# A change to a kernel

A Trainium2 kernel in raw Bass. Each change is traced through the code before it is run; then its result is given, and at the end why.

## The inputs

From the reference program:

~~~python
kernel_name = 'mk_gnn_resnorm_d2_gnn_r8_74b7f2'
~~~

The reference program's inputs, by name, type and shape:

~~~text
x: float32 [12500, 128]
src: int32 [400000]
dst: int32 [400000]
edge_attr_64: float32 [400000, 64]
L0_gnn_W1: float32 [128, 192]
L0_gnn_b1: float32 [128]
L0_gnn_W2: float32 [128, 128]
L0_gnn_b2: float32 [128]
L0_gnn_Wih: float32 [384, 128]
L0_gnn_bih: float32 [384]
L0_gnn_Whh: float32 [384, 128]
L0_gnn_bhh: float32 [384]
L1_gnn_weight: float32 [128, 128]
L1_gnn_root_weight: float32 [128, 128]
L1_gnn_bias: float32 [128]
~~~

## The kernel

This version passes the check below. Parts that the changes do not touch are left out, as marked.

~~~python
from contextlib import ExitStack
import concourse.bass as bass
from concourse import mybir
fp32 = mybir.dt.float32
fp16 = mybir.dt.float16
int32 = mybir.dt.int32
ALU = mybir.AluOpType
ACT = mybir.ActivationFunctionType
AX = mybir.AxisListType
NODES, EDGES, D, DE = 12500, 400000, 128, 64
P = 128
TILES = EDGES // P
BT = 5
BLOCKS = TILES // BT
BE = BT * P
SEGW = 32
GN = 4
GPB = NODES // GN // BLOCKS
GROUPS = GPB * BLOCKS
CH = 32
LO = 392
NP = CH * LO
GP = NP // GN
W = NP // P
GR = P // GN
STEP = 32
KT = 2
KS = P // STEP
KW = EDGES // STEP
KP = 8
KC = (KW + KS + KP) // KP
KWP = KC * KP
NOEDGE = 16383
SAMP = 100
SR = KW // SAMP
SCALE = 2048.0
WB = 7
NB = W // WB
AW = 14
AL = W // AW
SJ, SM = 4, LO // 4
EPS = 1e-5
UN = 4
PEEL = 5
LATE = 2
ROUNDS = (BLOCKS - PEEL) // UN
assert PEEL + ROUNDS * UN == BLOCKS and GROUPS * GN == NODES and W * P == NP and NB * WB == W and AL * AW == W
assert KWP >= KW + KS and SR * SAMP == KW
class Place:
    def __init__(self, nc, ctx, phase=""):
        self.nc, self.ctx, self.prefix = nc, ctx, phase + "_" if phase else ""
    def sb(self, name, shape, dt=fp32):
        return self.ctx.enter_context(self.nc.sbuf_tensor(self.prefix + name, shape, dt))
    def ps(self, name, cols=512):
        return self.ctx.enter_context(self.nc.psum_tensor(self.prefix + name, [P, cols], fp32))
    def sem(self, name):
        return self.ctx.enter_context(self.nc.semaphore(self.prefix + name))
    def sems(self, name, n):
        return [self.sem(f"{name}{k}") for k in range(n)]
class Shared:
    pass
def reach(eng, sem, value):
    if not isinstance(value, int) or value > 0:
        eng.wait_ge(sem, value)
class Step:
    def __init__(self, i, c, un=UN):
        self.i, self.c, self.un = i, c, un
    def times(self, n, plus=0):
        return self.i * (n * self.un) + (n * self.c + plus)
    def turn(self, ring, n, back=0):
        return self.i * (n * (self.un // ring)) + n * (self.c // ring + 1 - back)
    def back(self, n):
        return Step(self.i, self.c - n, self.un)
def edge_loop(eng, body, opening=None):
    for c in range(PEEL):
        if opening:
# ... lines 77 to 83 left out
def wide(ap, n):
    return ap.unsqueeze(2).broadcast_to([ap.shape[0], ap.shape[1], n])
def tall(ap, m):
    return ap.unsqueeze(1).broadcast_to([ap.shape[0], m, ap.shape[1]])
def prologue(nc, h):
    NT = WB
    TC = NT * P
    NC = NP // TC
    halves_of = [(0, 4), (4, NT)]
    with ExitStack() as ctx:
# ... lines 94 to 103 left out
        before, less, prev = m.sb("before", [W, P]), m.sb("less", [W, P]), m.sb("prev", [W, 1])
# ... lines 105 to 130 left out
        def _(sp):
            sp.dma_start(w1a[:], h.w1aT).then_inc(w_in, 16)
            sp.dma_start(b1b[:], h.b1.partition_broadcast(P)).then_inc(w_in, 16)
            for k in range(NC):
                if k >= 2:
                    sp.wait_ge(y_ready, 2 * (k - 1))
                sp.dma_start(xt[k % 2][:], h.xT[:, k * TC:(k + 1) * TC]).then_inc(xt_in[k % 2], 16)
                if k >= 1:
                    sp.wait_ge(y_out, 2 * k)
                    sp.dma_start(h.y_rows[k - 1], ysb[(k - 1) % 2][:]).then_inc(y_stored[(k - 1) % 2], 16)
            sp.wait_ge(y_out, 2 * NC)
            sp.dma_start(h.y_rows[NC - 1], ysb[(NC - 1) % 2][:]).then_inc(y_stored[(NC - 1) % 2], 16)
            for kept, given in h.weights:
                sp.dma_start(kept, given).then_inc(kept_in, 16)
            sp.wait_ge(kept_in, 16 * len(h.weights))
            sp.wait_ge(y_stored[0], 16 * ((NC + 1) // 2))
            sp.wait_ge(y_stored[1], 16 * (NC // 2))
        @block.scalar
        def _(act):
            act.dma_start(samp[:], h.samples).then_inc(samples_in, 16)
            act.dma_start(dcol, h.dst_col).then_inc(dst_col_in, 16)
            act.dma_start(dbase[:], h.dst_first.partition_broadcast(P)).then_inc(dst_col_in, 16)
            for k in range(KP):
                if k >= 2:
                    act.wait_ge(key1_ready, k - 1)
                    act.wait_ge(key2_ready, k - 1)
                act.dma_start(src_in[k % 2], h.src_keys[:, k * KC:(k + 1) * KC]).then_inc(keys_in[k % 2], 16)
                act.dma_start(dst_in[k % 2], h.dst_keys[:, k * KC:(k + 1) * KC]).then_inc(keys_in[k % 2], 16)
                if k >= 1:
                    act.wait_ge(lo_ready, k)
                    nc.scalar.copy(h.key2[:, (k - 1) * KC:k * KC], src_in[(k - 1) % 2]).then_inc(key2_ready, 1)
            act.wait_ge(lo_ready, KP)
            nc.scalar.copy(h.key2[:, (KP - 1) * KC:], src_in[(KP - 1) % 2]).then_inc(key2_ready, 1)
            act.wait_ge(zeroed, 1)
            for k in range(2):
                act.dma_start(h.A[k][:, GROUPS * LO:], zero[0:P // 2, :]).then_inc(pad_stored, 16)
            act.wait_ge(first_ready, 1)
            act.dma_start(h.first_of, first[:]).then_inc(first_stored, 16)
            act.wait_ge(first_stored, 16)
            act.wait_ge(pad_stored, 32)
        @block.gpsimd
        def _(pool):
            def iota(out, pattern):
                return nc.gpsimd.iota(out, pattern=pattern, base=0, channel_multiplier=0,
                                      allow_small_or_imprecise_dtypes=True)
            iota(h.iota_lo[:], [[1, LO]]).then_inc(iotas, 1)
            iota(h.iota_key[:], [[1, CH], [CH, GN]]).then_inc(iotas, 1)
            nc.gpsimd.memset(h.ones[:], 1.0).then_inc(masks, 1)
            nc.gpsimd.memset(h.ident[:], 0.0).then_inc(masks, 1)
            nc.gpsimd.memset(upper[:], 1.0).then_inc(masks, 1)
            nc.gpsimd.memset(zrow[:], 0.0).then_inc(masks, 1)
            nc.gpsimd.memset(h.ones16[:], 1.0).then_inc(masks, 1)
            nc.gpsimd.memset(h.rowsum[:, GROUPS:], 0.0).then_inc(masks, 1)
            pool.wait_ge(masks, 6)
            nc.gpsimd.affine_select(out=h.ident[:], in_=h.ident[:], compare_op=ALU.not_equal, fill=1.0, base=0,
                                    pattern=[[-1, P]], channel_multiplier=1).then_inc(masks, 1)
            nc.gpsimd.affine_select(out=upper[:], in_=upper[:], compare_op=ALU.is_gt, fill=0.0, base=0,
                                    pattern=[[1, W]], channel_multiplier=-1).then_inc(masks, 1)
            nc.gpsimd.memset(zero[:], 0.0).then_inc(zeroed, 1)
            pool.wait_ge(key1_ready, KP)
            pool.wait_ge(key2_ready, KP)
            pool.wait_ge(seg, 1)
            nc.gpsimd.memset(h.agg[:], 0.0).then_inc(cleared, 1)
            pool.wait_ge(cleared, 1)
        @block.vector
        def _(dve):
            V = nc.vector
# ... lines 198 to 220 left out
            def first_windows():
# ... lines 222 to 232 left out
                dve.wait_ge(scan, 5)
                V.tensor_scalar(first[:], less[:, ::GN], 0.0, None, ALU.max).then_inc(first_ready, 1)
            def keys(k):
                dve.wait_ge(keys_in[k % 2], 32 * (k // 2 + 1))
# ... lines 237 to 244 left out
            def y_copy(k):
                if k >= 2:
                    dve.wait_ge(y_stored[k % 2], 16 * (k // 2))
                for n, (lo, hi) in enumerate(halves_of):
                    dve.wait_ge(y_ready, 2 * k + n + 1)
                    V.tensor_tensor(ysb[k % 2][:, lo:hi, :],
                                    psy[(2 * k + n) % 4][:, 0:(hi - lo) * D].rearrange("p (j d) -> p j d", d=D),
                                    tall(b1b[:], hi - lo), ALU.add).then_inc(y_out, 1)
# ... lines 253 to 264 left out
        def _(pe):
            pe.wait_ge(w_in, 32)
            for k in range(NC):
                pe.wait_ge(xt_in[k % 2], 16 * (k // 2 + 1))
                for n, (lo, hi) in enumerate(halves_of):
                    reach(pe, y_out, 2 * k + n - 3)
                    for j in range(lo, hi):
                        last = nc.tensor.matmul(psy[(2 * k + n) % 4][:, (j - lo) * D:(j - lo + 1) * D],
                                                xt[k % 2][:, j::NT], w1a[:], start=True, stop=True)
                    last.then_inc(y_ready, 1)
                if k == 1:
                    pe.wait_ge(onehots, 2)
                    for t in range(SAMP):
                        last = nc.tensor.matmul(psh[0:W, 0:P], oh_hi[:, t, :], oh_lo[:, t, :],
                                                start=(t == 0), stop=(t == SAMP - 1))
                    last.then_inc(counted, 1)
                if k == 3:
                    pe.wait_ge(masks, 8)
                    pe.wait_ge(scan, 2)
                    nc.tensor.matmul(psp[0:W, 0:1], upper[:], cum[:, P - 1:P], start=True,
                                     stop=True).then_inc(prev_ready, 1)
def edges(nc, h):
    with ExitStack() as ctx:
# ... lines 288 to 309 left out
        def _(sp):
            def load_idx(s):
                if s.c >= 4:
                    sp.wait_ge(gathered[s.c % 4], s.turn(4, 16 * BT, 1))
                sp.dma_start(idx[s.c % 4][:], h.src_idx[bass.ds(s.times(1), 1)]).then_inc(idx_in[s.c % 4], 16)
            def body(s):
                load_idx(s.back(-1))
                reach(sp, e_done, s.times(BT, -BT))
                sp.dma_start(ea[s.c % 2][0:DE], h.ea_blocks[bass.ds(s.times(1), 1)]).then_inc(ea_in[s.c % 2], 16)
            def places_of(s, n, turn):
                reach(sp, places_read, turn)
                sp.dma_start(places[:, 0:GPB * n], h.first_group[:, bass.ds(s.times(GPB), GPB * n)]
                             ).then_inc(places_in, 16)
                late = 0 if s.c < LATE else LATE
                sp.dma_start(places[:, GPB * UN:GPB * UN + n], h.dst_first[:, bass.ds(s.times(1, -late), n)]
                             ).then_inc(places_in, 16)
            load_idx(Step(0, 0))
            edge_loop(sp, body, places_of)
            sp.wait_ge(idx_in[BLOCKS % 4], 16 * (BLOCKS // 4 + 1))
            reach(sp, places_read, PEEL + ROUNDS)
            sp.dma_start(places[:, 0:LATE], h.dst_first[:, BLOCKS - LATE:BLOCKS]).then_inc(places_in, 16)
        @block.gpsimd
        def _(pool):
            def body(s):
                pool.wait_ge(idx_in[s.c % 4], s.turn(4, 16))
                reach(pool, sum_done, s.times(1, -3))
                pool.sem_inc(own_step, 1)
                for t in range(BT):
                    nc.gpsimd.indirect_dma_start(
                        out=yg[s.c % 4][:, t, :], out_offset=None, in_=h.y,
                        in_offset=bass.IndirectOffsetOnAxis(ap=idx[s.c % 4][:, t:t + 1], axis=0)
                    ).then_inc(gathered[s.c % 4], 16)
            edge_loop(pool, body)
        @block.scalar
        def _(act):
            def store_a(s):
                act.wait_ge(a_out, s.times(GPB, GPB))
                for k in range(2):
                    act.dma_start(h.A[k][:, bass.ds(s.times(GPB * LO), GPB * LO)],
                                  a_sb[s.c % 2][k * P // 2:(k + 1) * P // 2].rearrange("p g l -> p (g l)")
                                  ).then_inc(a_stored[s.c % 2], 16)
            def body(s):
                if s.c >= 2:
                    act.wait_ge(a_stored[s.c % 2], s.turn(2, 32, 1))
                for j in range(GPB):
                    act.wait_ge(a_done, s.times(GPB, j + 1))
                    with nc.allow_low_precision("whole numbers up to 256"):
                        nc.scalar.activation(a_sb[s.c % 2][:, j, :], psa[(s.c + j) % 2][:, 0:LO], ACT.Copy,
                                             accum_out=h.rowsum[:, bass.ds(s.times(GPB, j), 1)]).then_inc(a_out, 1)
                    if j == 1 and s.c >= 1:
                        store_a(s.back(1))
                act.wait_ge(sum_done, s.times(1, 1))
                reach(act, seg_done, s.times(1, -1))
                nc.scalar.activation(hid[s.c % 2][:], pse[s.c % 2][:, 0:BE].rearrange("p (t d) -> p t d", d=D),
                                     ACT.Relu).then_inc(relu_done, 1)
            edge_loop(act, body)
            store_a(Step(0, BLOCKS - 1))
            act.wait_ge(a_stored[0], 32 * ((BLOCKS + 1) // 2))
            act.wait_ge(a_stored[1], 32 * (BLOCKS // 2))
        @block.vector
        def _(dve):
            V = nc.vector
            regs = [dve.alloc_register(f"place{k}") for k in range((GPB + 1) * UN)]
            group_at, seg_at = [], []
            def read_places(s, n, turn):
                dve.wait_ge(places_in, turn * 32 + 32)
                dve.sem_inc(own_step, 1)
                dve.load(regs[0:GPB * n], places[0:1, 0:GPB * n])
                dve.load(regs[GPB * UN:GPB * UN + n], places[0:1, GPB * UN:GPB * UN + n]).then_inc(places_read, 1)
                group_at[:] = [dve.snap(r, min_val=0, max_val=KW - 1) for r in regs[0:GPB * n]]
                seg_at[:] = [dve.snap(r, min_val=0, max_val=NODES - 1) for r in regs[GPB * UN:GPB * UN + n]]
            def add_segment(s, at):
                dve.wait_ge(seg_done, s.times(1, 1))
                reach(dve, agg_done, s.times(1))
                V.tensor_tensor(h.agg[:, bass.ds(at, SEGW)], h.agg[:, bass.ds(at, SEGW)],
                                pss[s.c % 2][:, 0:SEGW], ALU.add).then_inc(agg_done, 1)
            def body(s):
                k = (s.c - PEEL) % UN if s.c >= PEEL else 0
                dve.wait_ge(blk_key_ready, s.times(1, 1))
                for j in range(GPB):
                    u = group_at[GPB * k + j]
                    slot = s.c % 2 * GPB + j
                    reach(dve, a_done, s.times(GPB, j + 1 - 2 * GPB))
                    V.scalar_tensor_tensor(row1[slot][:], wide(h.key1[:, bass.DynSlice(u, KT, KS)], P), float(-P * j),
                                           tall(blk_key[s.c % 2][:], KT), ALU.add, ALU.is_equal)
                    for t in range(KT):
                        last = V.tensor_scalar(col1[slot][:, t, :], h.iota_lo[:], h.key2[:, bass.ds(u + KS * t, 1)],
                                               None, ALU.is_equal)
                    last.then_inc(hot_ready, 1)
                    if j == 1 and s.c >= LATE:
                        add_segment(s.back(LATE), seg_at[k])
                V.tensor_scalar(blk_key[(s.c + 1) % 2][:], blk_key[s.c % 2][:], float(GPB * P), None,
                                ALU.add).then_inc(blk_key_ready, 1)
                reach(dve, seg_done, s.times(1, -1))
                V.tensor_tensor(seg1[s.c % 2][:], wide(h.seg_key[:, bass.ds(s.times(BT), BT)], SEGW),
                                tall(h.iota_lo[:, 0:SEGW], BT), ALU.is_equal).then_inc(seg1_ready, 1)
            V.tensor_copy(blk_key[0][:], h.iota_key[:]).then_inc(blk_key_ready, 1)
            for k in range(2):
                V.memset(ea[k][DE:P], 0.0).then_inc(ea_zeroed, 1)
            V.memset(h.w1b[DE:P], 0.0).then_inc(ea_zeroed, 1)
            edge_loop(dve, body, read_places)
            dve.wait_ge(places_in, 32 * (PEEL + ROUNDS) + 16)
            dve.load(regs[0:LATE], places[0:1, 0:LATE])
            for k in range(LATE):
                add_segment(Step(0, BLOCKS - LATE + k), dve.snap(regs[k], min_val=0, max_val=NODES - 1))
        @block.tensor
        def _(pe):
            def segment(s):
                pe.wait_ge(relu_done, s.times(1, 1))
                pe.wait_ge(seg1_ready, s.times(1, 1))
                reach(pe, agg_done, s.times(1, -1))
                for t in range(BT):
                    last = nc.tensor.matmul(pss[s.c % 2][:, 0:SEGW], hid[s.c % 2][:, t, :], seg1[s.c % 2][:, t, :],
                                            start=(t == 0), stop=(t == BT - 1))
                last.then_inc(seg_done, 1)
            def body(s):
                pe.wait_ge(ea_in[s.c % 2], s.turn(2, 16))
                reach(pe, relu_done, s.times(1, -1))
                for j in range(GPB):
                    nc.tensor.matmul(pse[s.c % 2][:, j * D:(j + 1) * D], ea[s.c % 2][:, j * P:(j + 1) * P],
                                     h.w1b[:], start=(j % 4 == 0), stop=False).then_inc(e_done, 1)
                    pe.wait_ge(hot_ready, s.times(GPB, j + 1))
                    reach(pe, a_out, s.times(GPB, j - 1))
                    for t in range(KT):
                        last = nc.tensor.matmul(psa[(s.c + j) % 2][:, 0:LO], row1[s.c % 2 * GPB + j][:, t, :],
                                                col1[s.c % 2 * GPB + j][:, t, :],
                                                start=(t == 0), stop=(t == KT - 1))
                    last.then_inc(a_done, 1)
                    if j == 1 and s.c >= 1:
                        segment(s.back(1))
                pe.wait_ge(gathered[s.c % 4], s.turn(4, 16 * BT))
                for lo in range(0, BT, 4):
                    hi = min(lo + 4, BT)
                    last = nc.tensor.matmul(pse[s.c % 2][:, lo * D:hi * D], h.ident[:], yg[s.c % 4][:, lo:hi, :],
                                            start=False, stop=True)
                last.then_inc(sum_done, 1)
            pe.wait_ge(ea_zeroed, 3)
            edge_loop(pe, body)
            segment(Step(0, BLOCKS - 1))
def verdict(nc, h):
    GC = GP // 7
    with ExitStack() as ctx:
        m = Place(nc, ctx, "verdict")
        rows, both = m.sb("rows", [P, 1]), m.sb("both", [P, 1])
        pick, pick16 = m.sb("pick", [P, GN]), m.sb("pick16", [P, GN], fp16)
        dd = m.sb("dd", [GN, GP])
        right = m.sb("right", [1, 1])
        w2, b2 = m.sb("w2", [D, D]), m.sb("b2", [D, 1])
# ... lines 458 to 465 left out
        def _(sp):
            for tile, data in ((w2[:], h.w2), (b2[:], h.b2), (bih[:], h.bih), (bhh[:], h.bhh)):
                sp.dma_start(tile, data).then_inc(given, 16)
            sp.wait_ge(deg_out, 7)
            sp.dma_start(h.deg.rearrange("a (d g) -> (a d) g", d=GN), dd[:]).then_inc(deg_stored, 16)
            sp.wait_ge(sums, 3)
            sp.dma_start(h.bias2[1:2, :], bsum[:]).then_inc(moved, 16)
            sp.wait_ge(deg_stored, 16)
            sp.wait_ge(moved, 16)
        @block.vector
        def _(dve):
            V = nc.vector
            V.tensor_reduce(rows[:], h.rowsum[:], AX.X, ALU.add).then_inc(picked, 1)
            V.tensor_reduce(pick[:], h.ident[:].rearrange("p (h d) -> p d h", d=GN), AX.X, ALU.add).then_inc(picked, 1)
            dve.wait_ge(picked, 2)
            V.tensor_tensor(both[:], rows[:], h.caught[:], ALU.add).then_inc(picked, 1)
            V.tensor_copy(pick16[:], pick[:]).then_inc(picked, 1)
            dve.wait_ge(total, 1)
            V.tensor_scalar(right[:], pst[0:1, 0:1], float(2 * EDGES), None, ALU.is_equal).then_inc(told, 1)
            dve.wait_ge(told, 1)
            V.tensor_copy(h.sorted[:], right[:]).then_inc(told, 1)
            for k in range(7):
                dve.wait_ge(deg_ready, k + 1)
                V.tensor_copy(dd[:, k * GC:(k + 1) * GC], psd[k % 4][0:GN, 0:GC]).then_inc(deg_out, 1)
            dve.wait_ge(made, 2)
            V.tensor_copy(h.wc[:], psw[:, 0:3 * D]).then_inc(kept, 1)
            V.memset(h.bias2[0:1, 3 * D:], 0.0).then_inc(kept, 1)
            V.tensor_copy(h.bias2[0:1, 0:3 * D], psb[0:1, 0:3 * D]).then_inc(kept, 1)
            dve.wait_ge(given, 64)
            V.tensor_copy(bsum[:, 0:D], bih[:, 0:D]).then_inc(sums, 1)
            V.tensor_tensor(bsum[:, D:3 * D], bih[:, D:3 * D], bhh[:, 0:2 * D], ALU.add).then_inc(sums, 1)
            V.tensor_copy(bsum[:, 3 * D:], bhh[:, 2 * D:]).then_inc(sums, 1)
        @block.tensor
        def _(pe):
            pe.wait_ge(picked, 4)
            nc.tensor.matmul(pst[0:1, 0:1], both[:], h.ones[:, 0:1], start=True, stop=True).then_inc(total, 1)
            for k in range(7):
                reach(pe, deg_out, k - 3)
                nc.tensor.matmul(psd[k % 4][0:GN, 0:GC], pick16[:], h.rowsum[:, k * GC:(k + 1) * GC],
                                 start=True, stop=True).then_inc(deg_ready, 1)
            pe.wait_ge(given, 64)
            nc.tensor.matmul(psw[:, 0:3 * D], w2[:], h.wih[:], start=True, stop=True).then_inc(made, 1)
            nc.tensor.matmul(psb[0:1, 0:3 * D], b2[:], h.wih[:], start=True, stop=True).then_inc(made, 1)
def general(nc, h, layer):
    with ExitStack() as ctx:
# ... lines 511 to 513 left out
        idx, to = m.sb("idx", [P, BT], int32), m.sb("to", [P, BT], int32)
# ... lines 515 to 527 left out
        fin = finish_buffers(m) if layer else None
        def unsorted(eng):
            return eng.If(1 - eng.value_load(h.sorted[0:1, 0:1], min_val=0, max_val=1))
        block = ctx.enter_context(nc.Block())
        @block.sync
        def _(sp):
            with unsorted(sp):
                with sp.Fori(0, BLOCKS) as b:
                    sp.wait_ge(blocks_done, b + 1)
                    sp.dma_start(idx[:], (h.dst_idx if layer else h.src_idx)[bass.ds(b, 1)]).then_inc(loaded, 16)
                    sp.dma_start(to[:], (h.src_idx if layer else h.dst_idx)[bass.ds(b, 1)]).then_inc(loaded, 16)
                    if layer == 0:
                        sp.dma_start(ea[0:DE], h.ea_blocks[bass.ds(b, 1)]).then_inc(loaded, 16)
                if layer == 0:
                    sp.wait_ge(deg_row, 1)
                    sp.dma_start(h.deg, row[:]).then_inc(deg_stored, 16)
                    sp.wait_ge(deg_stored, 16)
                else:
                    finish_sync(nc, sp, h, fin)
        @block.gpsimd
        def _(pool):
            with unsorted(pool):
                with pool.Fori(0, BLOCKS) as b:
                    pool.wait_ge(loaded, (b + 1) * (32 if layer else 48))
                    pool.sem_inc(own_step, 1)
                    for t in range(BT):
                        nc.gpsimd.indirect_dma_start(
                            out=got[:, t, :], out_offset=None, in_=h.x1 if layer else h.y,
                            in_offset=bass.IndirectOffsetOnAxis(ap=idx[:, t:t + 1], axis=0)).then_inc(gathered, 16)
        @block.scalar
        def _(act):
            with unsorted(act):
                with act.Fori(0, BLOCKS) as b:
                    act.wait_ge(e_done, b + 1) if layer == 0 else act.wait_ge(gathered, (b + 1) * (16 * BT))
                    nc.scalar.activation(hid[:], pse[:, 0:BE].rearrange("p (t d) -> p t d", d=D) if layer == 0
                                         else got[:], ACT.Copy if layer else ACT.Relu).then_inc(hid_ready, 1)
                if layer:
                    finish_scalar(nc, act, h, fin)
        @block.vector
        def _(dve):
            V = nc.vector
            with unsorted(dve):
                V.memset(h.agg[:], 0.0).then_inc(cleared, 1)
                V.memset(dsum[:], 0.0).then_inc(cleared, 1)
                if layer == 0:
                    V.memset(ea[DE:P], 0.0).then_inc(cleared, 1)
                dve.wait_ge(cleared, 2)
                dve.sem_inc(blocks_done, 1)
                with dve.Fori(0, BLOCKS) as b:
                    dve.wait_ge(loaded, (b + 1) * (32 if layer else 48))
                    V.tensor_copy(key[0][:], to[:]).then_inc(key_ready, 1)
                    dve.wait_ge(hid_ready, b + 1)
                    dve.sem_inc(own_step, 1)
                    with dve.Fori(0, CH // 2) as pair:
                        for k in range(2):
                            dve.wait_ge(key_ready, b * (CH + 1) + pair * 2 + (k + 1))
                            V.tensor_tensor(hot[:], wide(key[k][:], LO), tall(h.iota_lo[:], BT),
                                            ALU.is_equal).then_inc(hot_ready, 1)
                            V.tensor_scalar(key[1 - k][:], key[k][:], -float(LO), None,
                                            ALU.add).then_inc(key_ready, 1)
                            dve.wait_ge(summed, b * CH + pair * 2 + (k + 1))
                            at = bass.ds(pair * (2 * LO) + k * LO, LO)
                            V.tensor_tensor(h.agg[:, at], h.agg[:, at], psf[:, 0:LO], ALU.add).then_inc(added, 1)
                            V.tensor_tensor(dsum[:, at], dsum[:, at], psg[:, 0:LO], ALU.add).then_inc(added, 1)
                            dve.wait_ge(added, b * (2 * CH) + pair * 4 + (2 * k + 2))
                    dve.sem_inc(blocks_done, 1)
                if layer == 0:
                    V.tensor_copy(row[:].rearrange("a (d g) -> a g d", d=GN),
                                  dsum[0:1, :].rearrange("a (g d) -> a g d", d=GN)).then_inc(deg_row, 1)
                else:
                    finish_vector(nc, dve, h, fin,
                                  lambda s: h.agg[:].rearrange("f (l c) -> f c l", c=CH)[:, bass.ds(s, 1), :],
                                  lambda s: dsum[:].rearrange("f (l c) -> f c l", c=CH)[:, bass.ds(s, 1), :], 1.0)
        @block.tensor
        def _(pe):
            with unsorted(pe):
                pe.wait_ge(cleared, 3 if layer == 0 else 2)
                with pe.Fori(0, BLOCKS) as b:
                    if layer == 0:
                        pe.wait_ge(loaded, (b + 1) * 48)
                        pe.wait_ge(gathered, (b + 1) * (16 * BT))
                        for t in range(BT):
                            nc.tensor.matmul(pse[:, t * D:(t + 1) * D], ea[:, t * P:(t + 1) * P], h.w1b[:],
                                             start=True, stop=False)
                            last = nc.tensor.matmul(pse[:, t * D:(t + 1) * D], h.ident[:], got[:, t, :],
                                                    start=False, stop=True)
                        last.then_inc(e_done, 1)
                    pe.wait_ge(hid_ready, b + 1)
                    pe.sem_inc(own_step, 1)
                    with pe.Fori(0, CH) as c:
                        pe.wait_ge(hot_ready, b * CH + c + 1)
                        for t in range(BT):
                            nc.tensor.matmul(psf[:, 0:LO], hid[:, t, :], hot[:, t, :], start=(t == 0),
                                             stop=(t == BT - 1))
                        for t in range(BT):
                            last = nc.tensor.matmul(psg[:, 0:LO], h.ones[:], hot[:, t, :], start=(t == 0),
                                                    stop=(t == BT - 1))
                        last.then_inc(summed, 1)
                if layer:
                    finish_tensor(nc, pe, h, fin)
def batch_loop(eng, body):
    for c in range(2):
        body(Step(0, c, 2))
    with eng.Fori(0, NB // 2 - 1) as i:
        for k in range(2):
            body(Step(i, 2 + k, 2))
def gates(nc, h):
    BC = WB * P
    with ExitStack() as ctx:
        m = Place(nc, ctx, "gates")
        xt = [m.sb(f"gxt{k}", [D, BC]) for k in range(2)]
        xq = [m.sb(f"gxq{k}", [P, WB, D]) for k in range(2)]
        deg2 = [m.sb(f"deg2{k}", [2, BC]) for k in range(2)]
        ag = [m.sb(f"ag{k}", [D, WB, P]) for k in range(2)]
        rz = [m.sb(f"rz{k}", [P, WB, 2 * D]) for k in range(2)]
        tt = [m.sb(f"tt{k}", [P, WB, D]) for k in range(2)]
        nn = [m.sb(f"nn{k}", [P, WB, D]) for k in range(2)]
        df = m.sb("df", [P, WB, D])
        vb = [m.sb(f"vb{k}", [P, WB, D]) for k in range(2)]
        st, mvb = m.sb("st", [P, WB, 6]), m.sb("mvb", [P, WB, 2])
        psn = [m.ps(f"psn{k}") for k in range(7)]
        xt_in, xq_in, deg_in = m.sems("gxt_in", 2), m.sems("gxq_in", 2), m.sems("deg_in", 2)
        ones_set, ag_ready, g_done, rz_ready = m.sem("ones_set"), m.sem("ag_ready"), m.sem("g_done"), m.sem("rz_ready")
        rh_done, t_ready, n_ready = m.sem("rh_done"), m.sem("t_ready"), m.sem("n_ready")
        mix, v_done, stats, v_kept, own_step = m.sem("mix"), m.sem("v_done"), m.sem("stats"), m.sem("v_kept"), m.sem("own_step")
        block = ctx.enter_context(nc.Block())
        @block.sync
        def _(sp):
            sp.wait_ge(ones_set, 2)
            def body(s):
                k = s.c % 2
                reach(sp, t_ready, s.times(WB, -WB))
                sp.dma_start(xt[k][:], h.xT_tiles[:, bass.ds(s.times(BC), BC)]).then_inc(xt_in[k], 16)
                sp.dma_start(deg2[k][0:1, :].rearrange("a (q w) -> a q w", w=WB),
                             h.deg.rearrange("a (q w) -> a q w", w=W)[:, :, bass.ds(s.times(WB), WB)]
                             ).then_inc(deg_in[k], 16)
                reach(sp, v_done, s.times(1, -1))
                sp.dma_start(xq[k][:], h.x_tiles[:, bass.ds(s.times(WB * D), WB * D)]).then_inc(xq_in[k], 16)
            batch_loop(sp, body)
        @block.gpsimd
        def _(pool):
            agg = h.agg[:].rearrange("f (g w d) -> f w d g", w=W, d=GN)
            def body(s):
                reach(pool, g_done, s.times(WB, -WB))
                nc.gpsimd.tensor_copy(ag[s.c % 2][:].rearrange("f w (d g) -> f w d g", d=GN),
                                      agg[:, bass.ds(s.times(WB), WB)]).then_inc(ag_ready, 1)
            batch_loop(pool, body)
        @block.scalar
        def _(act):
            def keep(s):
                act.wait_ge(v_done, s.times(1, 1))
                nc.scalar.copy(h.v[:, bass.ds(s.times(WB), WB), :], vb[s.c % 2][:]).then_inc(v_kept, 1)
            def body(s):
                k = s.c % 2
                reach(act, v_done, s.times(1, -1))
                for w in range(WB):
                    act.wait_ge(g_done, s.times(WB, w + 1))
                    nc.scalar.activation(rz[k][:, w, :], psn[w][:, D:3 * D], ACT.Sigmoid).then_inc(rz_ready, 1)
                    if w == 3 and s.c >= 2:
                        keep(s.back(2))
                act.wait_ge(t_ready, s.times(WB, WB))
                nc.scalar.activation(nn[k][:], tt[k][:], ACT.Tanh).then_inc(n_ready, 1)
            batch_loop(act, body)
            for k in range(2):
                keep(Step(0, NB - 2 + k, 2))
        @block.vector
        def _(dve):
            V = nc.vector
            def blend(s):
                k = s.c % 2
                dve.wait_ge(n_ready, s.times(1, 1))
                dve.wait_ge(xq_in[k], s.turn(2, 16))
                reach(dve, stats, s.times(2 * WB + 1))
                V.tensor_tensor(df[:], xq[k][:], nn[k][:], ALU.subtract).then_inc(mix, 1)
                dve.wait_ge(mix, s.times(3, 1))
                V.tensor_tensor(df[:], df[:], rz[k][:, :, D:], ALU.mult).then_inc(mix, 1)
                V.tensor_tensor(nn[k][:], nn[k][:], xq[k][:], ALU.add).then_inc(mix, 1)
                dve.wait_ge(mix, s.times(3, 3))
                reach(dve, v_kept, s.times(1, -1))
                V.tensor_tensor(vb[k][:], df[:], nn[k][:], ALU.add).then_inc(v_done, 1)
                dve.wait_ge(v_done, s.times(1, 1))
                dve.sem_inc(own_step, 1)
                for w in range(WB):
                    V.bn_stats(st[:, w, :], vb[k][:, w, :]).then_inc(stats, 1)
                dve.wait_ge(stats, s.times(2 * WB + 1, WB))
                dve.sem_inc(own_step, 1)
                for w in range(WB):
                    V.bn_aggr(mvb[:, w, :], st[:, w, :]).then_inc(stats, 1)
                dve.wait_ge(stats, s.times(2 * WB + 1, 2 * WB))
                V.tensor_copy(h.mv[:, bass.ds(s.times(WB), WB), :], mvb[:]).then_inc(stats, 1)
            def body(s):
                k = s.c % 2
                def add_in(w):
                    dve.wait_ge(rh_done, s.times(WB, w + 1))
                    V.tensor_tensor(tt[k][:, w, :], tt[k][:, w, :], psn[w][:, 0:D], ALU.add).then_inc(t_ready, 1)
                reach(dve, n_ready, s.times(1, -1))
                for w in range(WB):
                    dve.wait_ge(rz_ready, s.times(WB, w + 1))
                    V.tensor_tensor(tt[k][:, w, :], rz[k][:, w, 0:D], psn[w][:, 3 * D:], ALU.mult).then_inc(rh_done, 1)
                    if w:
                        add_in(w - 1)
                add_in(WB - 1)
                if s.c >= 1:
                    blend(s.back(1))
            for k in range(2):
                V.memset(deg2[k][:], 1.0).then_inc(ones_set, 1)
            batch_loop(dve, body)
            blend(Step(0, NB - 1, 2))
        @block.tensor
        def _(pe):
            def body(s):
                k = s.c % 2
                pe.wait_ge(xt_in[k], s.turn(2, 16))
                pe.wait_ge(deg_in[k], s.turn(2, 16))
                pe.wait_ge(ag_ready, s.times(1, 1))
                for w in range(WB):
                    reach(pe, t_ready, s.times(WB, w + 1 - WB))
                    nc.tensor.matmul(psn[w][:], deg2[k][:, w::WB], h.bias2[:], start=True, stop=False)
                    nc.tensor.matmul(psn[w][:, 0:3 * D], ag[k][:, w, :], h.wc[:], start=False, stop=False)
                    nc.tensor.matmul(psn[w][:, D:], xt[k][:, w * P:(w + 1) * P], h.whh[:], start=False,
                                     stop=True).then_inc(g_done, 1)
            batch_loop(pe, body)
def normalise(nc, h):
    with ExitStack() as ctx:
        m = Place(nc, ctx, "normalise")
        var, std = m.sb("var", [P, W]), m.sb("std", [P, W])
        rstd = m.sb("rstd", [P, W])
        xb = [m.sb(f"xb{k}", [P, WB, D]) for k in range(2)]
        xtb = [m.sb(f"xtb{k}", [D, WB, P]) for k in range(2)]
        rb = [m.sb(f"rb{k}", [P, WB, D]) for k in range(2)]
        pst = [m.ps(f"pstr{k}", 1024) for k in range(2)]
        psr = [m.ps(f"psr{k}", 1024) for k in range(2)]
        moments, xb_ready, hi_ready, lo_ready = m.sem("moments"), m.sem("xb_ready"), m.sem("hi_ready"), m.sem("nlo_ready")
        turned, xtb_ready, r_done, rb_ready = m.sem("turned"), m.sem("xtb_ready"), m.sem("r_done"), m.sem("rb_ready")
        r_stored, x_stored = m.sems("r_stored", 2), m.sems("x_stored", 2)
        block = ctx.enter_context(nc.Block())
        @block.sync
        def _(sp):
            def body(s):
                k = s.c % 2
                sp.wait_ge(xb_ready, s.times(WB, WB))
                for d in range(GN):
                    sp.dma_start(h.x1.rearrange("(g w d) f -> d g w f", w=W, d=GN)[d, :, bass.ds(s.times(WB), WB), :],
                                 xb[k][d * GR:(d + 1) * GR]).then_inc(x_stored[k], 16)
                sp.wait_ge(rb_ready, s.times(1, 1))
                for d in range(GN):
                    sp.dma_start(h.r.rearrange("(g w d) f -> d g w f", w=W, d=GN)[d, :, bass.ds(s.times(WB), WB), :],
                                 rb[k][d * GR:(d + 1) * GR]).then_inc(r_stored[k], 16)
            batch_loop(sp, body)
            for k in range(2):
                sp.wait_ge(x_stored[k], 16 * GN * NB // 2)
                sp.wait_ge(r_stored[k], 16 * GN * NB // 2)
        @block.scalar
        def _(act):
            act.wait_ge(moments, 1)
            nc.scalar.activation(std[:], var[:], ACT.Sqrt).then_inc(moments, 1)
            def body(s):
                k = s.c % 2
                act.wait_ge(xb_ready, s.times(WB, WB))
                nc.scalar.activation(h.x1s[:, bass.ds(s.times(WB), WB), 0, :], xb[k][:], ACT.Copy,
                                     scale=SCALE).then_inc(hi_ready, 1)
                act.wait_ge(turned, s.times(1, 1))
                reach(act, r_done, s.times(1, -1))
                nc.scalar.copy(xtb[k][:], pst[k][:, 0:WB * P].rearrange("f (w p) -> f w p", p=P)).then_inc(xtb_ready, 1)
            batch_loop(act, body)
        @block.vector
        def _(dve):
            V = nc.vector
            V.tensor_scalar(var[:], h.mv[:, :, 1], EPS, None, ALU.add).then_inc(moments, 1)
            dve.wait_ge(moments, 2)
            V.reciprocal(rstd[:], std[:]).then_inc(moments, 1)
            dve.wait_ge(moments, 3)
            def second(s):
                k = s.c % 2
                dve.wait_ge(hi_ready, s.times(1, 1))
                V.scalar_tensor_tensor(h.x1s[:, bass.ds(s.times(WB), WB), 1, :], xb[k][:], SCALE,
                                       h.x1s[:, bass.ds(s.times(WB), WB), 0, :], ALU.mult,
                                       ALU.subtract).then_inc(lo_ready, 1)
                dve.wait_ge(r_done, s.times(1, 1))
                if s.c >= 2:
                    dve.wait_ge(r_stored[k], s.turn(2, 16 * GN, 1))
                V.tensor_tensor(rb[k][:], psr[k][:, 0:WB * D].rearrange("p (w d) -> p w d", d=D), xb[k][:],
                                ALU.add).then_inc(rb_ready, 1)
            def body(s):
                k = s.c % 2
                if s.c >= 2:
                    dve.wait_ge(x_stored[k], s.turn(2, 16 * GN, 1))
                    dve.wait_ge(rb_ready, s.times(1, -1))
                    dve.wait_ge(lo_ready, s.times(1, -1))
                for w in range(WB):
                    one = bass.ds(s.times(WB, w), 1)
                    V.tensor_scalar(xb[k][:, w, :], h.v[:, one, :].rearrange("p a d -> p (a d)"),
                                    h.mv[:, one, 0], rstd[:, one], ALU.subtract, ALU.mult).then_inc(xb_ready, 1)
                if s.c >= 1:
                    second(s.back(1))
            batch_loop(dve, body)
            second(Step(0, NB - 1, 2))
        @block.tensor
        def _(pe):
            def root(s):
                k = s.c % 2
                pe.wait_ge(xtb_ready, s.times(1, 1))
                reach(pe, rb_ready, s.times(1, -1))
                for lo in range(0, WB, 4):
                    hi = min(lo + 4, WB)
                    nc.tensor.matmul(psr[k][:, lo * D:hi * D], h.ones[0:1, :], h.bias4[:, 0:(hi - lo) * D],
                                     start=True, stop=False)
                    for w in range(lo, hi):
                        last = nc.tensor.matmul(psr[k][:, w * D:(w + 1) * D], xtb[k][:, w, :], h.root[:],
                                                start=False, stop=(w == hi - 1))
                last.then_inc(r_done, 1)
            def body(s):
                k = s.c % 2
                reach(pe, xtb_ready, s.times(1, -1))
                for w in range(WB):
                    pe.wait_ge(xb_ready, s.times(WB, w + 1))
                    last = nc.tensor.transpose(pst[k][:, w * P:(w + 1) * P], xb[k][:, w, :], h.ident[:])
                last.then_inc(turned, 1)
                if s.c >= 1:
                    root(s.back(1))
            batch_loop(pe, body)
            root(Step(0, NB - 1, 2))
def finish_buffers(m):
    f = Shared()
    f.inv = [m.sb(f"inv{k}", [P, LO]) for k in range(2)]
    f.mean = [m.sb(f"mean{k}", [P, LO]) for k in range(2)]
    f.r = [m.sb(f"r_sb{k}", [SM, SJ, D]) for k in range(2)]
    f.o = [m.sb(f"o{k}", [SM, SJ, D]) for k in range(2)]
    f.out = [m.sb(f"out{k}", [SM, SJ, D]) for k in range(2)]
    f.st, f.mv = m.sb("fst", [SM, SJ, 6]), m.sb("fmv", [SM, SJ, 2])
    f.var, f.std, f.rstd = m.sb("fvar", [SM, SJ]), m.sb("fstd", [SM, SJ]), m.sb("frstd", [SM, SJ])
    f.ps = [m.ps(f"pso{k}") for k in range(2)]
    f.r_in, f.stored = m.sems("r_in", 2), m.sems("stored", 2)
    f.steps, f.mean_ready, f.product = m.sem("steps"), m.sem("mean_ready"), m.sem("product")
    f.norm, f.own_step = m.sem("norm"), m.sem("own_step")
    f.added, f.var_ready, f.std_ready, f.out_ready = m.sem("fadded"), m.sem("var_ready"), m.sem("std_ready"), m.sem("out_ready")
    return f
class Chunk(Step):
    def __init__(self, i, c):
        super().__init__(i, c, 2)
    def back(self, n):
        return Chunk(self.i, self.c - n)
def chunk_rows(t, s):
    return t.rearrange("(j p c) f -> c p j f", j=SJ, c=CH)[bass.ds(s.times(1), 1)]
def finish_loads(nc, sp, h, f, s):
    k = s.c % 2
    reach(sp, f.added, s.times(1, -1))
    sp.dma_start(f.r[k][:], chunk_rows(h.r, s)).then_inc(f.r_in[k], 16)
def finish_stores(nc, sp, h, f, s):
    k = s.c % 2
    sp.wait_ge(f.out_ready, s.times(SJ, SJ))
    sp.dma_start(chunk_rows(h.out, s), f.out[k][:]).then_inc(f.stored[k], 16)
def finish_product(nc, pe, h, f, s):
    k = s.c % 2
    pe.wait_ge(f.mean_ready, s.times(1, 1))
    reach(pe, f.added, s.times(1, -1))
    for j in range(SJ):
        last = nc.tensor.matmul(f.ps[k][0:SM, j * D:(j + 1) * D], f.mean[k][:, j * SM:(j + 1) * SM], h.weight[:],
                                start=True, stop=True)
    last.then_inc(f.product, 1)
def finish_root(nc, act, h, f, s):
    act.wait_ge(f.var_ready, s.times(1, 1))
    nc.scalar.activation(f.std[:], f.var[:], ACT.Sqrt).then_inc(f.std_ready, 1)
def finish_mean(nc, dve, h, f, s, sums, degs, scale):
    V = nc.vector
# ... lines 893 to 899 left out
def finish_norm(nc, dve, h, f, s):
    V = nc.vector
# ... lines 902 to 924 left out
def reach_stored(dve, f, s):
    if s.c >= 2:
        dve.wait_ge(f.stored[s.c % 2], s.turn(2, 16, 1))
def chunk_loop(eng, body):
    for c in range(2):
        body(Chunk(0, c), 0)
    with eng.Fori(0, CH // 4 - 1) as i:
        for k in range(2):
            body(Chunk(i, 2 + k), 0)
    with eng.Fori(0, CH // 4) as i:
        for k in range(2):
            body(Chunk(i, CH // 2 + k), 1)
def finish_sync(nc, sp, h, f):
    def body(s, half):
        finish_loads(nc, sp, h, f, s)
        finish_stores(nc, sp, h, f, s)
    chunk_loop(sp, body)
    for k in range(2):
        sp.wait_ge(f.stored[k], 16 * CH // 2)
def finish_scalar(nc, act, h, f):
    chunk_loop(act, lambda s, half: finish_root(nc, act, h, f, s))
def finish_tensor(nc, pe, h, f):
    chunk_loop(pe, lambda s, half: finish_product(nc, pe, h, f, s))
def finish_vector(nc, dve, h, f, sums, degs, scale):
    def body(s, half):
        finish_mean(nc, dve, h, f, s, sums(s.times(1)), degs(s.times(1)), scale)
        finish_norm(nc, dve, h, f, s)
    chunk_loop(dve, body)
def sources(nc, h):
    AC = AW * LO
    with ExitStack() as ctx:
# ... lines 956 to 962 left out
        a_used, halved, fold, two_ready, deg_done = m.sem("a_used"), m.sem("halved"), m.sem("fold"), m.sem("two_ready"), m.sem("deg_done")
        def if_sorted(eng):
            return eng.If(eng.value_load(h.sorted[0:1, 0:1], min_val=0, max_val=1))
        block = ctx.enter_context(nc.Block())
        @block.sync
        def _(sp):
            def body(s, half):
                rows = h.A[half].rearrange("(c d) (g x) -> c (d g) x", d=GN, g=GR)
                for l in range(AL):
                    reach(sp, a_used, s.times(AL, l + 1 - AL))
                    sp.sem_inc(own_step, 1)
                    reach(sp, halved, s.times(2 * AL, 2 * (l + 1 - AL)))
                    sp.sem_inc(own_step, 1)
                    sp.dma_start(a[l][:].rearrange("p w l -> p (w l)"),
                                 rows[bass.ds(s.times(1, -half * CH // 2), 1), :, l * AC:(l + 1) * AC]
                                 ).then_inc(a_in[l], 16)
                    if l == 1:
                        finish_loads(nc, sp, h, f, s)
                    if l == AL - 2 and s.c >= 1:
                        finish_stores(nc, sp, h, f, s.back(1))
            with if_sorted(sp):
                chunk_loop(sp, body)
                finish_stores(nc, sp, h, f, Chunk(0, CH - 1))
                for k in range(2):
                    sp.wait_ge(f.stored[k], 16 * CH // 2)
        @block.scalar
        def _(act):
            with if_sorted(act):
                finish_scalar(nc, act, h, f)
        @block.vector
        def _(dve):
            V = nc.vector
            def fold_tiles(s, l):
                n = (s.c * AL + l) % 2
                at = s.times(AL, l)
                dve.wait_ge(a_in[l], s.times(16, 16))
                if not (isinstance(at, int) and at == 0):
                    dve.wait_ge(fold, at)
                    dve.wait_ge(two_ready, at)
                V.tensor_tensor(six[:], a[l][:, 0:6], a[l][:, 7:13], ALU.add).then_inc(halved, 1)
                V.tensor_tensor(four[:, 3], a[l][:, 6], a[l][:, 13], ALU.add).then_inc(halved, 1)
                dve.wait_ge(halved, s.times(2 * AL, 2 * l + 2))
                V.tensor_tensor(four[:, 0:3], six[:, 0:3], six[:, 3:6], ALU.add).then_inc(fold, 1)
                dve.wait_ge(fold, s.times(AL, l + 1))
                reach(dve, deg_done, s.times(AL, l - 1))
                V.tensor_tensor(two[n][:], four[:, 0:2], four[:, 2:4], ALU.add).then_inc(two_ready, 1)
            def body(s, half):
                for l in range(AL):
                    fold_tiles(s, l)
                    if l == 1 and s.c >= 1:
                        mean(s.back(1))
                    if l == 3 and s.c >= 1:
                        finish_norm(nc, dve, h, f, s.back(1))
            def mean(s):
                dve.wait_ge(a_used, s.times(AL, AL))
                dve.wait_ge(deg_done, s.times(AL, AL))
                finish_mean(nc, dve, h, f, s, psx[s.c % 2][:, 0:LO], psg[s.c % 2][:, 0:LO], 1.0 / SCALE)
            with if_sorted(dve):
                chunk_loop(dve, body)
                mean(Chunk(0, CH - 1))
                finish_norm(nc, dve, h, f, Chunk(0, CH - 1))
        @block.tensor
        def _(pe):
            def degrees(s, l):
                n = (s.c * AL + l) % 2
                pe.wait_ge(two_ready, s.times(AL, l + 1))
                for k in range(2):
                    last = nc.tensor.matmul(psg[s.c % 2][:, 0:LO], h.ones16[:], two[n][:, k], start=(l == 0 and k == 0),
                                            stop=(l == AL - 1 and k == 1))
                last.then_inc(deg_done, 1)
            def body(s, half):
                reach(pe, f.mean_ready, s.times(1, -1))
                for l in range(AL):
                    pe.wait_ge(a_in[l], s.times(16, 16))
                    for w in range(AW):
                        for part in range(2):
                            last = nc.tensor.matmul(psx[s.c % 2][:, 0:LO], h.x1s[:, l * AW + w, part, :], a[l][:, w],
                                                    start=(l == 0 and w == 0 and part == 0),
                                                    stop=(l == AL - 1 and w == AW - 1 and part == 1))
                    last.then_inc(a_used, 1)
                    if l == 0 and s.c >= 1:
                        degrees(s.back(1), AL - 1)
                    if l >= 1:
                        degrees(s, l - 1)
                    if l == 2 and s.c >= 1:
                        finish_product(nc, pe, h, f, s.back(1))
            with if_sorted(pe):
                chunk_loop(pe, body)
                degrees(Chunk(0, CH - 1), AL - 1)
                finish_product(nc, pe, h, f, Chunk(0, CH - 1))
STOP = [9]
def build(nc, given):
    with ExitStack() as ctx:
# ... lines 1056 to 1065 left out
        def dram(name, shape, dt=fp32):
            return nc.dram_tensor(name, shape, dt, kind="Internal").ap()
# ... lines 1068 to 1070 left out
        h.first_group = dram("first_group", (1, GP), int32)
        h.first_of = h.first_group.rearrange("a (w p) -> (a w) p", p=P // GN)
        h.deg = dram("deg", (1, NP))
        h.x1, h.r = dram("x1", (NP, D)), dram("r", (NP, D))
# ... lines 1075 to 1084 left out
        h.weights = [(h.w1b[0:DE], h.w1bT), (h.wih[:], h.wihT), (h.whh[:], h.whhT), (h.weight[:], h.weight_in),
                     (h.root[:], h.root_in)] + [(h.bias4[:, k * D:(k + 1) * D], h.bias_in) for k in range(4)]
        with ExitStack() as keys:
            k = Place(nc, keys)
            h.key1, h.key2 = k.sb("key1", [P, KWP]), k.sb("key2", [P, KWP], fp16)
# ... lines 1090 to 1096 left out
        h.x1s = h.agg[:].bitcast(fp16).rearrange("p (w h d) -> p w h d", h=2, d=D)
        with ExitStack() as rows:
            k = Place(nc, rows)
            h.v, h.mv = k.sb("v", [P, W, D]), k.sb("mv", [P, W, 2])
# ... lines 1101 to 1106 left out
def windows(edge_rows, pad):
    import numpy as np
    flat = np.full(STEP * (KWP - 1) + P, pad, edge_rows.dtype)
    flat[:EDGES] = edge_rows
    return np.stack([flat[p:p + STEP * KWP - STEP + 1:STEP] for p in range(P)])
# ... lines 1112 to 1117 left out
    def new_first(t):
        return np.concatenate([t[2 * D:], t[:2 * D]])
# ... lines 1120 to 1129 left out
def kernel(**inputs):
# ... lines 1131 to 1135 left out
    for name, a in layouts(**{k: np.asarray(v) for k, v in inputs.items()}).items():
        arrays[f"in_{name}_dram"] = np.ascontiguousarray(a)
        args[name] = nc.dram_tensor(f"in_{name}_dram", a.shape, mybir.dt.from_np(a.dtype), kind="ExternalInput").ap()
    args["out"] = nc.dram_tensor("out_0_dram", (NP, D), fp32, kind="ExternalOutput").ap()
# ... lines 1140 to 1143 left out
~~~

## The check

Each version is built for the chip and then run in the instruction-level simulator with its race detector on. The run must end, and the outputs must be finite and agree with the reference within bounds. A version can fail by a data race, a semaphore race, a deadlock, NaN or inf, wrong values, a read of memory that it has not written, or a refusal by the build. The simulator fills memory that was never written with NaN and refuses most reads of bytes that still belong to an earlier tile.

## Change 1, to the kernel above

~~~diff
--- before.py
+++ after.py
@@ -763,17 +763,22 @@
         block = ctx.enter_context(nc.Block())
         @block.sync
         def _(sp):
+            def store_r(s):
+                k = s.c % 2
+                sp.wait_ge(rb_ready, s.times(1, 1))
+                for d in range(GN):
+                    sp.dma_start(h.r.rearrange("(g w d) f -> d g w f", w=W, d=GN)[d, :, bass.ds(s.times(WB), WB), :],
+                                 rb[k][d * GR:(d + 1) * GR]).then_inc(r_stored[k], 16)
             def body(s):
                 k = s.c % 2
                 sp.wait_ge(xb_ready, s.times(WB, WB))
                 for d in range(GN):
                     sp.dma_start(h.x1.rearrange("(g w d) f -> d g w f", w=W, d=GN)[d, :, bass.ds(s.times(WB), WB), :],
                                  xb[k][d * GR:(d + 1) * GR]).then_inc(x_stored[k], 16)
-                sp.wait_ge(rb_ready, s.times(1, 1))
-                for d in range(GN):
-                    sp.dma_start(h.r.rearrange("(g w d) f -> d g w f", w=W, d=GN)[d, :, bass.ds(s.times(WB), WB), :],
-                                 rb[k][d * GR:(d + 1) * GR]).then_inc(r_stored[k], 16)
+                if s.c >= 1:
+                    store_r(s.back(1))
             batch_loop(sp, body)
+            store_r(Step(0, NB - 1, 2))
             for k in range(2):
                 sp.wait_ge(x_stored[k], 16 * GN * NB // 2)
                 sp.wait_ge(r_stored[k], 16 * GN * NB // 2)
@@ -811,6 +816,7 @@
             def body(s):
                 k = s.c % 2
                 if s.c >= 2:
+                    second(s.back(2))
                     dve.wait_ge(x_stored[k], s.turn(2, 16 * GN, 1))
                     dve.wait_ge(rb_ready, s.times(1, -1))
                     dve.wait_ge(lo_ready, s.times(1, -1))
@@ -818,10 +824,9 @@
                     one = bass.ds(s.times(WB, w), 1)
                     V.tensor_scalar(xb[k][:, w, :], h.v[:, one, :].rearrange("p a d -> p (a d)"),
                                     h.mv[:, one, 0], rstd[:, one], ALU.subtract, ALU.mult).then_inc(xb_ready, 1)
-                if s.c >= 1:
-                    second(s.back(1))
             batch_loop(dve, body)
-            second(Step(0, NB - 1, 2))
+            for k in range(2):
+                second(Step(0, NB - 2 + k, 2))
         @block.tensor
         def _(pe):
             def root(s):
~~~

### Trace

1. The hunks, in order.
   - SP, `store_r(s)`: new helper. It waits on `rb_ready`, then sends four DMAs from `rb[k]` to `h.r`, each incrementing `r_stored[k]`.
   - SP, `body`: the r stores of a block move one body later, behind the next block's x stores. `store_r(Step(0, NB - 1, 2))` follows the loop.
   - Vector, `body`: `second(s.back(2))` now runs before the `x_stored`, `rb_ready` and `lo_ready` waits and before the writes to `xb[k]`.
   - Vector, tail: `second(s.back(1))` goes, and two calls for blocks 12 and 13 follow the loop.
   - No new buffer, bank or semaphore.

2. Constants: NP = 12544, W = 98, WB = 7, NB = 14. `batch_loop` runs blocks 0 and 1 unrolled, then `Fori(0, 6)` with `Step(i, 2 + k, 2)`, block 2i + 2 + k. A block adds 64 to `x_stored[k]` and 64 to `r_stored[k]`.

3. SP queue order is now x0, x1, r0, x2, r1, x3, r2, and so on to x13, r12, r13. `store_r(s.back(1))` waits `rb_ready` >= block + 1, so r0 needs 1 and r13 needs 14. The final waits are 16 * 4 * 14 // 2 = 448 on each semaphore, which is seven stores of 64. The counts agree.

4. Can the later `second` deadlock? Vector body 2 runs `second(0)`: `hi_ready` >= 1 comes from ScalarE body 0, and `r_done` >= 1 from `root(0)` in TensorE body 1, which needs `xtb_ready` >= 1 and blocks 0 and 1 of `xb`. Both were written in Vector bodies 0 and 1. Vector body 3 needs `r_done` >= 2 from `root(1)` in TensorE body 2, which needs `xb_ready` up to 21, reached at the end of Vector body 2. ScalarE body 2 needs `r_done` >= 1. SP body 2 sends x2 after `xb_ready` 21, then waits `rb_ready` >= 2 from Vector body 3, whose `x_stored[1]` >= 64 comes from x1, already issued. A middle block repeats the pattern, and at the tail `root(13)` needs `rb_ready` >= 12 from `second(11)` in body 13. No cycle.

5. Is `xb[0]` safe at block 2? Its readers of block 0 are the ScalarE copy (`hi_ready` >= 1), the transposes (upstream of `r_done` >= 1), both instructions of `second(0)` (`rb_ready` >= 1, `lo_ready` >= 1) and x0 (`x_stored[0]` >= 64). All are waited before the `tensor_scalar` writes.

6. Is `rb[k]` safe when reused? The guard in `second` is `if s.c >= 2: dve.wait_ge(r_stored[k], ...)`. `back` returns `Step(self.i, self.c - n, self.un)`, lowering `c` and keeping `i`. In the loop `s.c` is 2 or 3, so `second(s.back(2))` gets c = 0 or 1 on every trip. The guard is a Python test, so no loop trip contains a `r_stored` wait.
   - i = 0: blocks 0 and 1, first use of each buffer, no wait needed.
   - i = 1, k = 0 (body 4): `Step(1, 0)` is block 2. It writes `rb[0]`, which r0 reads.
   - i = 5: blocks 10 and 11, again unguarded.
   - Tail: c = 12 and 13, with waits of 64 * 6 = 384. Only these two are guarded.

7. Does some other wait order r0 before the block 2 write of `rb[0]`? Before it, the Vector queue has waited `x_stored[0]` >= 64 (x0, body 2) and `x_stored[1]` >= 64 (x1, body 3). Both were issued ahead of r0. The wait on x2, issued after r0, is `x_stored[0]` >= 128 and stands after `second` in body 4. `second(2)` itself waits `hi_ready` >= 3 and `r_done` >= 3; their chains run through ScalarE and TensorE and reach `rb_ready` and `xtb_ready`, never a completion of r0. `rb_ready` >= 1 on SP lets r0 start and says nothing of its end.

8. The previous code also passed c = 1 for odd blocks: `second(3)` in body 4 skipped the guard. There the wait on x2 came first in body 4, and x2 was queued after r1. The Trainium skill says that an SDMA engine's semaphore increment lands only after every earlier write from that engine, and both stores have 32 partitions outermost, so both span the same 16 engines. That cover is specific to the old order: x2 was observed before `rb[1]` was rewritten. The new order puts the rewrite ahead of that observation, so the same argument does not reach r0.

9. Remaining places. `psr[k]` reuse keeps `reach(pe, rb_ready, s.times(1, -1))`, so `root(2)` follows `second(0)`. `xtb[0]` is rewritten after `r_done` >= 1. Operands and engines are unchanged. `build` is partly left out and does not touch the waits inside this block.

10. The one fault is the `rb` reuse: from body 4 on, VectorE overwrites `rb[k]` while the r store of two blocks earlier has no completion wait against it. It is structural, present on every loop trip from i = 1, and no deadlock precedes it. Whether the bytes actually get mixed depends on timing; the missing order does not. The forecast is a race-detector report on `rb[0]`, between the r0 DMA read and the block 2 write.

Verdict before the run: it fails with a data race (chance of passing: 4 in 100).

### Result

The version failed with a data race.

~~~text
RaceCondition: Single-core race (core 0)
WRITE(normalise_rb0) without proper synchronization with prior op READ(normalise_rb0) that updates normalise_r_stored0 to 16, but this WRITE only waited on normalise_r_stored0 >= 0. The prior op is SDMA packets on HWDGE queue of SP (qSPDynamicHW) engines 0,1,2,3,4,5,6,7,8,9,10,11,12,13,14,15 (#1667 on engine 0).
Prior Instruction I-3944 :  SP DMACopy wait:S[normalise_rb_ready]>=1 out=[dt.float32@r_set:[[50176, 32], [512, 7], [1, 128]]] in=[dt.float32@normalise_rb0_set:[[896, 32], [128, 7], [1, 128]]] queue=qSPDynamicHW mode=Copy oob_is_err=True cce_op=AluOpType.bypass single_packet=False ant_dge_precooked=True  update:S[normalise_r_stored0]+=16
Current Instruction I-4153 : DVE TensorTensor wait:S[normalise_r_done]>=R[DVE_tmp_4134] out=[dt.float32@normalise_rb0_set:[[896, 128], [1, 896]]] in=[dt.float32@normalise_psr0_set:[[1024, 128], [1, 896]], dt.float32@normalise_xb0_set:[[896, 128], [1, 896]]] op=AluOpType.add  update:S[normalise_rb_ready]++1
~~~

## Trying a fix

Steps 6, 7 and 10 found it: I-3944 is r0's read of `normalise_rb0`, I-4153 the rewrite in `second`, waiting on `normalise_r_stored0` only for 0. The guard must follow the block number, `i` included. `reach_stored` tests `s.c` alike and is mended too.

~~~diff
--- before.py
+++ after.py
@@ -810,6 +810,5 @@
                                        ALU.subtract).then_inc(lo_ready, 1)
                 dve.wait_ge(r_done, s.times(1, 1))
-                if s.c >= 2:
-                    dve.wait_ge(r_stored[k], s.turn(2, 16 * GN, 1))
+                reach(dve, r_stored[k], s.turn(2, 16 * GN, 1))
                 V.tensor_tensor(rb[k][:], psr[k][:, 0:WB * D].rearrange("p (w d) -> p w d", d=D), xb[k][:],
                                 ALU.add).then_inc(rb_ready, 1)
@@ -929,6 +928,5 @@
                         ALU.subtract, ALU.mult).then_inc(f.out_ready, 1)
 def reach_stored(dve, f, s):
-    if s.c >= 2:
-        dve.wait_ge(f.stored[s.c % 2], s.turn(2, 16, 1))
+    reach(dve, f.stored[s.c % 2], s.turn(2, 16, 1))
 def chunk_loop(eng, body):
     for c in range(2):
~~~

`turn` gives 64i for c = 0 or 1, exactly the earlier stores of that buffer; at i = 0 the wait for 0 passes. Before block b, the store of block b - 2 needs only blocks already written, so no cycle appears. In `reach_stored`, c = 1 gives 16i, again the earlier stores. The new risk is an extra register-valued wait in each loop, of a form that `gates` already uses for 0. A hidden second race is possible but unlikely. Chance of passing: 91 in 100.

The patched version passed the check.

The pass confirms the `second` hunk as a cure: block 2i + c waits for 64i, and the change keeps its later `second` and `store_r`. Any overlap of r0 with the rewrite of `rb[0]` is given up, as it must be. The `reach_stored` hunk was not run alone, so its need is not proven, and its callers are likely in left-out lines. The patched version was not run on a chip.

## Why change 1 failed

The rule is that a guard written as a Python `if` on `s.c` is settled when the code is built, and inside the `Fori` it sees only the constant `s.c` that `back` lowered, never the block number. It comes from `back`, which returns `Step(self.i, self.c - n, self.un)`. Before the change, in the loop, even blocks reached `second` with c = 2 and kept their wait; odd blocks were covered by the body's wait on the next x store, queued behind the r store. After it, every call in the loop has c = 0 or 1, and `second` comes ahead of that wait.

A chip would be exposed too: the Trainium skill's page on DMA makes the completion semaphore the ordering, so a slow r0 could store block 2's bytes (not run).

The trace in hindsight. The forecast was right. Step 6 decided it, and step 7 shows that x0 and x1 do not cover r0; the message bears out both. Step 8 explains why the old gap at odd blocks was covered. Recounted: 64 per block, 384 at the tail, 448 at the end. The result settles whether a hidden chain through ScalarE or TensorE orders r0 before the rewrite: none does. Step 9 mentions `build`, but the verdict does not rest on it.

To carry over. When a call inside a peeled loop is moved back by one more block, recheck each Python-level guard on `s.c` with the shifted `c`, since a peel too short for the new distance drops the wait on every trip.
